# A change to a kernel

A Trainium2 kernel in raw Bass. Each change is traced through the code before it is run; then its result is given, and at the end why.

## The inputs

From the reference program:

~~~python
kernel_name = 'mk_gnn_preln_d2_gnn_r8_fe1c5e'
~~~

The reference program's inputs, by name, type and shape:

~~~text
x: float32 [6250, 128]
src: int32 [206250]
dst: int32 [206250]
edge_attr_128: float32 [206250, 128]
L0_gnn_W: float32 [128, 128]
L0_gnn_b: float32 [128]
L0_gnn_gamma: float32 [128]
L0_gnn_beta: float32 [128]
L1_gnn_u: float32 [64, 128]
L1_gnn_W1: float32 [384, 128]
L1_gnn_b1: float32 [128]
L1_gnn_W2: float32 [128, 128]
L1_gnn_b2: float32 [128]
L1_gnn_W3: float32 [128, 128]
L1_gnn_b3: float32 [128]
~~~

## The kernel

This version passes the check below. Parts that the changes do not touch are left out, as marked.

~~~python
import math
from contextlib import ExitStack
import concourse.bass as bass
from concourse import mybir
F32 = mybir.dt.float32
BF16 = mybir.dt.bfloat16
F16 = mybir.dt.float16
I32 = mybir.dt.int32
I16 = mybir.dt.int16
ALU = mybir.AluOpType
ACT = mybir.ActivationFunctionType
AX = mybir.AxisListType
P = 128
GT = 5
GE = GT * P
CG = 4
CT = CG * GT
W = 32
WT = 6
CP = CT * WT
WC = 96
R = 3
WN = 3
TS = 80
SPARES = 16
# ... lines 26 to 28 left out
def gnn_kernel(nc, x, src, dst, edge_attr, w_gcn, b_gcn, gamma, beta, u, w1, b1, w2, b2, w3, b3, out):
    N, D = x.shape
# ... lines 31 to 37 left out
    S = -(-E // (R * CT * P))
    STEPS = S
    GB = S * CG
# ... lines 41 to 43 left out
    AW = N + WC
# ... lines 45 to 63 left out
    with ExitStack() as ctx:
        def sb(name, shape, dt=F32, scope=ctx):
            return scope.enter_context(nc.sbuf_tensor(name, shape, dt))
        def bank(name, shape, scope):
            return scope.enter_context(nc.psum_tensor(name, shape, F32))
# ... lines 69 to 79 left out
        acc = sb("acc", [P, 2, AW])
        rel = sb("rel", [P, R, GT, GB], I16)
# ... lines 82 to 85 left out
        slot_now = sb("slot_now", [P, R, S])
# ... lines 87 to 91 left out
        iota_c = sb("iota_c", [P, WC])
# ... lines 93 to 127 left out
        before = sb("before", [P, GC + 1])
# ... lines 129 to 191 left out
        def gather_spares(pool, bounded, spare_in):
            pool.wait_ge(bounded, 1)
            pool.indirect_dma_start(spare_raw[:], None, src_elements,
                                    bass.IndirectOffsetOnAxis(ap=spare_int[:], axis=0)).then_inc(spare_in, 16)
        def turn_bases(pe, ps_base, bounded, based):
            pe.wait_ge(bounded, 1)
            pe.transpose(ps_base[0:1, 0:SPARES], spare[:, WN + 1:WN + 2], ident[0:SPARES, 0:SPARES]).then_inc(based, 1)
# ... lines 199 to 208 left out
        def turn_spares(pe, ps_keys, ps_lows, keyed, turned_back):
            pe.wait_ge(keyed, 1)
            pe.transpose(ps_keys[:, 0:SPARES], spare_keys[:], ident[0:SPARES, 0:SPARES])
            pe.transpose(ps_lows[:, 0:SPARES], spare_lows[:], ident[0:SPARES, 0:SPARES]).then_inc(turned_back, 1)
# ... lines 213 to 231 left out
        hot_ready, counted, low_made, placed_deg, deg_step = (
            sem(f"deg_{n}", degree) for n in "hot counted low_made placed step".split())
        BATCHES = CC // DB
        def make_hot(v, b):
# ... lines 236 to 239 left out
            v.tensor_tensor(hot[b % HOTS][:], offsets.unsqueeze(2).to_broadcast(whole),
                            iota_deg[:].unsqueeze(1).to_broadcast(whole), ALU.is_equal).then_inc(hot_ready, 1)
# ... lines 242 to 276 left out
        with ExitStack() as scope:
# ... lines 278 to 295 left out
            in_chunk = sb("in_chunk", [GB, CG], scope=scope)
            of_chunk = sb("of_chunk", [GB, S], scope=scope)
            by_slot = sb("by_slot", [GB, R, CG, W], scope=scope)
            by_count = sb("by_count", [GB, R, WT, CG, GT], scope=scope)
# ... lines 300 to 304 left out
            turn = [bank(f"turn{k}", [P, 8, P], scope) for k in range(2)]
            ps_turn = [turn[k][:, 0:BC, :].rearrange("p b f -> p (b f)") for k in range(2)]
            ps_lin = [turn[k][:, BC:2 * BC, :].rearrange("p b f -> p (b f)") for k in range(2)]
            ps_rows_t = bank("ps_rows_t", [P, 8, P], scope)
            low_rows = ps_rows_t[0:1, 0:BC, :].rearrange("a b f -> a (b f)")[:, 0:R * GB]
            high_rows = ps_rows_t[0:1, BC:2 * BC, :].rearrange("a b f -> a (b f)")[:, 0:R * GB]
            ps_x = bank("ps_x", [P, 512], scope)
            ps_y = bank("ps_y", [P, 512], scope)
# ... lines 313 to 325 left out
            assert BATCHES == 9
# ... lines 327 to 329 left out
            assert FB % X_PARTS == 0
            x_in = [sem(f"x_in{k}", scope) for k in range(X_PARTS + 1)]
            with nc.Block() as block:
                @block.sync
                def _(sp):
# ... lines 335 to 344 left out
                    for k, vec in enumerate((b_gcn, gamma, beta, b1, b2)):
# ... lines 346 to 348 left out
                    sp.dma_start(xs[0:TAILN, FB, :], x[FB * P:N, :]).then_inc(x_in[X_PARTS], 16)
# ... lines 350 to 362 left out
                def _(pool):
# ... lines 364 to 372 left out
                    for first, fill in ((last, NOWHERE), (last + OVER, 0.0), (last + GE, NOWHERE)):
                        ins = pool.affine_select(out=pen[:], in_=pen[:], compare_op=ALU.is_ge, fill=fill,
                                                 base=first - 1, pattern=[[-1, GE]], channel_multiplier=-GE)
                        link(ins)
                    pool.sem_inc(pen_ok, 1)
                    for target, pattern, base in (
                            (iota_c, [[1, WC]], 0), (iota_w, [[1, W]], 0), (iota_deg, [[1, WT], [0, CT]], 0),
                            (slot_row, [[0, CG], [1, W]], 0), (deg_row, [[1, WT], [0, CT]], 0)):
# ... lines 381 to 386 left out
                    for r in range(R):
                        whole = [GB, CG, W]
                        pool.tensor_tensor(by_slot[:, r], in_chunk[:].unsqueeze(2).to_broadcast(whole),
                                           lim[:, r:r + 1].unsqueeze(2).to_broadcast(whole), ALU.mult)
                    for r in range(R):
                        whole = [GB, WT, CG, GT]
                        ins = pool.tensor_tensor(by_count[:, r].rearrange("p n c t -> p n (c t)")
                                                 .rearrange("p n (c t) -> p n c t", t=GT),
                                                 in_chunk[:].unsqueeze(1).unsqueeze(3).to_broadcast(whole),
                                                 tile_min[:, r, :].unsqueeze(1).unsqueeze(1).to_broadcast(whole), ALU.mult)
# ... lines 397 to 422 left out
                    pool.memset(acc[:, 1, :], 0.0)
                    pool.wait_ge(consts, CONSTS)
                @block.vector
                def _(v):
# ... lines 427 to 430 left out
                    v.tensor_reduce(in_chunk[:], ident[0:GB, 0:GB].rearrange("p (n g) -> p g n", g=CG), AX.X, ALU.add)
                    v.tensor_reduce(of_chunk[:], ident[0:GB, 0:GB].rearrange("p (n g) -> p n g", g=CG), AX.X,
                                    ALU.add).then_inc(chosen, 1)
                    v.wait_ge(counting, 1)
                    v.tensor_copy(iota_node[:], count_row[0:CP, 0:P].unsqueeze(2).to_broadcast([CP, P, S]))
                    link(v.tensor_copy(iota_key[:], count_row[:].unsqueeze(2).to_broadcast([P, KEYS, 2])))
# ... lines 437 to 440 left out
                    v.tensor_reduce(tile_min[:], edge_f[:].rearrange("g r (t e) -> g r t e", t=GT), AX.X, ALU.min)
                    link(v.tensor_reduce(tile_max[:], raw_d[:].rearrange("g r (t e) -> g r t e", t=GT), AX.X, ALU.max))
# ... lines 443 to 450 left out
                    v.scalar_tensor_tensor(out=lim[:, 2 * R:], in0=widest[:, 0:1], scalar=float(W),
                                           in1=widest[:, 1:2], op0=ALU.mult, op1=ALU.max).then_inc(lims, 1)
                    for r in range(R):
                        v.tensor_tensor(drow[:, r, :].rearrange("g (t e) -> g t e", t=GT),
                                        edge_f[:, r, :].rearrange("g (t e) -> g t e", t=GT),
                                        tile_min[:, r, :].unsqueeze(2).to_broadcast([GB, GT, P]), ALU.subtract)\
# ... lines 457 to 474 left out
                    v.tensor_reduce(chunk_row[:, 0, :], low_rows.rearrange("a (c g) -> a c g", g=CG), AX.X, ALU.min)\
                     .then_inc(chunks_ok, 1)
                    v.tensor_reduce(chunk_row[:, 1, :], high_rows.rearrange("a (c g) -> a c g", g=CG), AX.X, ALU.max)
# ... lines 478 to 505 left out
                    def bn_part(c):
                        v.wait_ge(lin_saved, c + 1)
                        return v.bn_stats(bstats[:, c, :], h_t[:, c * NC:min(N, (c + 1) * NC)])
# ... lines 509 to 545 left out
                def _(act):
                    def save_turn(k):
                        act.wait_ge(turned, k + 1)
                        if k < R:
                            act.copy(drel[:, k * GB:(k + 1) * GB].rearrange("p g t -> p t g"), turn[k % 2][:, 0:GT, 0:GB])\
                               .then_inc(turn_read, 1)
                        else:
                            act.copy(rel[:, k - R], turn[k % 2][:, 0:GT, 0:GB]).then_inc(turn_read, 1)
# ... lines 554 to 564 left out
                    for c in range(CHUNKS + 1):
# ... lines 566 to 571 left out
                        if c >= 1:
                            k = c - 1
                            act.wait_ge(lin_ready, k + 1)
                            act.activation(h_t[:, k * NC:min(N, (k + 1) * NC)],
                                           ps_lin[k % 2][:, 0:min(N, (k + 1) * NC) - k * NC], ACT.Identity,
# ... lines 577 to 580 left out
                def _(pe):
                    def turn_rows(k):
# ... lines 583 to 586 left out
                        for t in range(GT):
                            ins = pe.transpose(turn[k % 2][:, t, 0:GB], rows.rearrange(order, t=GT)[:, t, :],
# ... lines 589 to 653 left out
        span = nc.values_load(span_int[0:1, 0:1], min_val=0, max_val=N * W)
        chunk_span = nc.values_load(span_int[0:1, 1:2], min_val=0, max_val=N)
        degree_passes = nc.snap(span // (W * WT) + 1)
        chunk_passes = nc.snap(chunk_span // WC + 1)
        with ExitStack() as scope:
            ps_tally = bank("ps_tally", [P, 512], scope)
            ps_degree = bank("ps_degree", [P, 512], scope)
            with nc.If(degree_passes > 1):
                with nc.Fori(1, degree_passes):
# ... lines 663 to 669 left out
                    with nc.Block() as block:
# ... lines 671 to 684 left out
                        def _(pe):
                            for b in range(BATCHES):
                                pe.wait_ge(hot_ready, b + 1)
                                with pe.Fori(0, DB) as c:
                                    pe.matmul(ps_tally[0:CP, bass.ds(c + b * DB, 1)],
                                              hot[b % HOTS][:, bass.ds(c, 1)].rearrange("p c n t -> p (c n t)"),
                                              ones_col[:], start=True, stop=True).then_inc(counted, 1)
                            for r in range(R):
# ... lines 693 to 696 left out
                                with pe.Fori(int(r == 0), S - int(r == R - 1)) as c:
                                    pe.matmul(ps_degree[:, 0:NB],
                                              low_hot[r][:, :, bass.ds(c, 1)].rearrange("p n c -> p (n c)"),
                                              block_hot[:, r, :, bass.ds(c, 1)].rearrange("p n c -> p (n c)"),
# ... lines 701 to 705 left out
        attr = sb("attr", [P, R * CG, GE])
# ... lines 707 to 712 left out
        x_again = attr[:].rearrange("p g e -> p (g e)")[:, 0:NB * P].rearrange("p (b f) -> p b f", f=P)
# ... lines 714 to 716 left out
        def load_attr(sp, a, groups):
            c, r = divmod(a, R)
            first = (r * GB + c * CG) * GE
            sp.dma_start(attr[:, r * CG:r * CG + groups, :],
                         edge_attr[first:first + groups * GE, :].rearrange("(g p t) f -> p g (t f)", p=P, t=GT))\
              .then_inc(attr_in[r], 16)
        KEY_BATCHES = -(-MC // KB)
        with ExitStack() as scope:
            scaled = sb("scaled", [P, CHUNKS, NC], scope=scope)
            spare_shift, spare_hot = (sb(n, [P, GC, SPARES], scope=scope) for n in ("spare_shift", "spare_hot"))
# ... lines 727 to 737 left out
            ps_rows = [bank(f"ps_rows{k}", [P, BC, P], scope) for k in range(ROWS)]
            ps_self = [bank(f"ps_self{k}", [P, NC], scope) for k in range(2)]
            ps_plan = bank("ps_plan", [P, 512], scope)
            ps_keys, ps_lows = (bank(n, [P, KB * P], scope) for n in ("ps_keys", "ps_lows"))
# ... lines 742 to 759 left out
            def held(b):
                return min(KB, MC - b * KB)
            with nc.Block() as block:
                @block.gpsimd
                def _(pool):
# ... lines 765 to 768 left out
                    def gather_sources(k):
# ... lines 770 to 772 left out
                        pool.indirect_dma_start(src_raw[:, k, :], None, src_elements,
                                                bass.IndirectOffsetOnAxis(ap=begin_int[:, k:k + 1], axis=0))\
# ... lines 775 to 783 left out
                    pool.memset(acc[:, 0, NB * P:], 0.0)
                @block.tensor
                def _(pe):
# ... lines 787 to 803 left out
                    def turn_keys(b):
# ... lines 805 to 809 left out
                        for k in range(held(b)):
# ... lines 811 to 854 left out
                def _(act):
# ... lines 856 to 870 left out
                    def save_low(b):
# ... lines 872 to 874 left out
                        act.copy(low_16[:, b % 2, 0:held(b), :], low_int[:, b % 2, 0:held(b), :]).then_inc(lows_ok, 1)
                    def save_keys(b):
                        n = min(held(b) * P, MAIN - b * KB * P)
                        part = slice(b * KB * P, b * KB * P + n)
                        act.wait_ge(keys_turned, b + 1)
                        act.copy(key[:, part], ps_keys[:, 0:n])
                        act.copy(src_lo[:, part], ps_lows[:, 0:n]).then_inc(keys_saved, 1)
# ... lines 882 to 898 left out
                def _(v):
# ... lines 900 to 906 left out
                    v.memset(h_t[:, N:], 0.0)
# ... lines 908 to 921 left out
                    link(v.tensor_tensor(begins[:], inner[:], plan_cum.unsqueeze(1).to_broadcast([P, WN + 1, GC]), ALU.add))
                    link(v.tensor_scalar(begins[:], begins[:], float(E), None, ALU.min))
                    v.tensor_copy(begin_int[:], begins[:, 0, :]).then_inc(begins_ok, 1)
                    link(v.tensor_tensor(sizes[:], begins[:, 1:, :],
                                         begins[:, 0, :].unsqueeze(1).to_broadcast([P, WN, GC]), ALU.subtract))
                    link(v.tensor_scalar(sizes_int[:, 0, :], sizes[:, WN - 1, :], float(P - 1), None, ALU.add))
                    v.tensor_scalar(sizes_16[:], sizes[:, :, 0:MC].unsqueeze(3).to_broadcast([P, WN, MC, 2]), FAR, None,
# ... lines 929 to 933 left out
                    def mark(n):
                        whole = [P, MC, P // 2, 2]
                        return v.tensor_tensor(passed[:, n].rearrange("p k (r b) -> p k r b", b=2),
                                               iota_edge.rearrange("p (r b) -> p r b", b=2).unsqueeze(1).to_broadcast(whole),
                                               sizes_16[:, n].unsqueeze(2).to_broadcast(whole), ALU.is_ge)
                    def count_spares():
                        v.wait_ge(before_ready, 1)
                        link(v.tensor_copy(before[:], plan_before))
                        link(v.tensor_scalar(span_row[:, 2:3], before[0:1, GC:], -0.75, float(W * WT) / SPARES, ALU.add, ALU.mult))
                        link(v.tensor_tensor(span_row[:, 3:4], span_row[:, 2:3], span_row[:, 0:1], ALU.max))
                        v.tensor_copy(more_int[:], span_row[:, 3:4])
                    def split_sources(b):
                        n = held(b)
# ... lines 947 to 992 left out
                def _(sp):
                    for a in range(R):
                        load_attr(sp, a, CG)
                    sp.dma_start(w1_sb[:], w1.rearrange("(k p) n -> p k n", p=P)).then_inc(mlp_in, 16)
                    sp.dma_start(w2_sb[:], w2).then_inc(mlp_in, 16)
                    sp.dma_start(w3_sb[:], w3).then_inc(mlp_in, 16)
                    sp.dma_start(b3_rows[:], b3.rearrange("(a n) -> a n", a=1).to_broadcast([P, P])).then_inc(mlp_in, 16)
        more = nc.values_load(more_int[0:1, 0:1], min_val=0, max_val=N * W)
        passes = nc.snap(more // (W * WT) + 1)
        OCT = 8
        QUAD = 4
        OCTS = TS // OCT
# ... lines 1005 to 1024 stand in the diff
            return OCTS * s if s <= SHORT else OCTS * (s - 1) + SPARES // OCT
        def first_tile(s):
            return MAIN if s == SHORT else TS * (s - (s > SHORT))
        with ExitStack() as scope:
# ... lines 1029 to 1041 stand in the diff
                "last_in spare_added").split())
            (spares_chosen, spares_summed, spares_bounded, spares_based, spare_in, spares_keyed, spares_turned) = (
                sem(f"pass_{n}", scope) for n in (
                "spares_chosen spares_summed spares_bounded spares_based spare_in spares_keyed spares_turned").split())
            pass_scratch = [counts_sb[k][:].rearrange("p h s -> p (h s)")[:, 0:2 * GC * SPARES].bitcast(F32)
                            .rearrange("p (k j) -> p k j", j=SPARES) for k in range(2)]
            pass_bank = [ps_counts[k][:].rearrange("p a b -> p (a b)") for k in range(2)]
            with nc.Fori(0, passes) as slot_pass:
                with nc.If(slot_pass > 0):
                    with nc.Block() as block:
                        @block.sync
                        def _(sp):
                            for s in (summed, last_in, x_loaded, *attr_in):
                                sp.sem_clear(s)
                            for a in range(R):
                                load_attr(sp, a, CG)
                        @block.tensor
                        def _(pe):
                            for s in (hots, built, saved, taken, spares_chosen, spares_keyed):
# ... lines 1061 to 1066 left out
                        def _(pool):
                            pool.dma_reset()
                            for s in (attr_hots, sums_saved, place_hots, placed, added,
# ... lines 1070 to 1074 left out
                    with nc.Block() as block:
# ... lines 1076 to 1085 left out
                        def _(v):
                            link = chained(v, pass_step)
                            v.tensor_scalar(iota_w[:], iota_w[:], float(W), None, ALU.add)
                            v.memset(key[:, 0:MAIN], NOWHERE)
                            v.tensor_scalar(slot_node[:], slot_node[:], float(W), None, ALU.add)
                            link(v.tensor_scalar(before[:], before[:], -float(SPARES), None, ALU.add))
# ... lines 1092 to 1097 left out
                with nc.Fori(0, chunk_passes) as chunk_pass:
                    with nc.If(chunk_pass > 0):
                        with nc.Block() as block:
                            @block.sync
                            def _(sp):
                                for s in (summed, last_in, x_loaded, *attr_in):
                                    sp.sem_clear(s)
                                for a in range(R):
                                    load_attr(sp, a, CG)
                            @block.tensor
                            def _(pe):
                                for s in (hots, built, saved, taken):
# ... lines 1110 to 1114 left out
                            def _(pool):
                                pool.dma_reset()
                                for s in (attr_hots, sums_saved, place_hots, placed, added,
# ... lines 1118 to 1120 left out
                            def _(v):
# ... lines 1122 to 1124 left out
                                v.tensor_scalar(slot_now[:], slot_now[:], -float(WC), None, ALU.add)
                                link(v.tensor_scalar(starts[:], starts[:], float(WC), None, ALU.add))
                                v.tensor_scalar(starts_int[:], starts[:], float(N), None, ALU.min)
                    with nc.Block() as block:
                        @block.sync
                        def _(sp):
                            for a in range(R, CC):
                                c, r = divmod(a, R)
                                sp.wait_ge(summed, a - R + 1)
                                groups = min(CG, FULL - r * GB - c * CG)
                                for g in range(groups, CG):
                                    sp.dma_start(attr[:, r * CG + g, :], attr_last).then_inc(last_in, 16)
                                if groups < CG:
                                    sp.wait_ge(last_in, 16 * (CG - groups))
                                load_attr(sp, a, groups)
                            sp.wait_ge(summed, CC)
                            for c in range(CHUNKS - 1):
                                sp.dma_start(x_again[:, c * BC:(c + 1) * BC, :], x_full[:, c * BC:(c + 1) * BC, :])\
                                  .then_inc(x_loaded, 16)
                            sp.wait_ge(x_loaded, 16 * (CHUNKS - 1))
                        @block.gpsimd
# ... lines 1146 to 1154 stand in the diff
                            def save_quad(s, k):
                                n = quads_before(s) + k
                                act.wait_ge(built, n + 1)
                                if k == 0 and s >= 2:
                                    act.wait_ge(multiplied, s - 1)
                                act.copy(counts_sb[s % 2][:].rearrange("p h (n t) -> p h n t", n=WN)
# ... lines 1161 to 1190 stand in the diff
                            base_regs = [v.alloc_register(f"base{j}") for j in range(SPARE_ADDS)]
                            def make_oct(s, b):
                                n = octs_before(s) + b
                                if n >= 2:
                                    v.wait_ge(built, 2 * (n - 1))
                                first = first_tile(s) + b * OCT
                                tiles = slice(first, first + OCT)
                                whole = [P, OCT // 2, P, 2]
                                v.tensor_tensor(lo_hot[:, n % 2],
                                                src_lo[:, tiles].rearrange("p (b c) -> p b c", c=2).unsqueeze(2)
                                                .to_broadcast(whole),
                                                iota_lo[:].unsqueeze(1).to_broadcast(whole), ALU.is_equal)
                                whole = [P, OCT // 2, KEYS, 2]
                                v.tensor_tensor(key_hot[:, n % 2],
                                                key[:, tiles].rearrange("p (b c) -> p b c", c=2).unsqueeze(2)
                                                .to_broadcast(whole),
                                                iota_key[:].unsqueeze(1).to_broadcast(whole), ALU.is_equal)\
# ... lines 1208 to 1224 stand in the diff
                                    v.wait_ge(taken, s)
                                new = ps_product[s % 2][:, 0:SLOTS].rearrange("p (n t) -> p t n", n=WN)
                                mine = acc[:, 0, first_tile(s) * WN:(first_tile(s) + TS) * WN].rearrange("p (t n) -> p t n", n=WN)
                                v.scalar_tensor_tensor(out=mine, in0=new, scalar=UNSCALE, in1=mine, op0=ALU.mult, op1=ALU.add)\
                                 .then_inc(taken, 1)
                            def take_spares():
                                v.wait_ge(multiplied, SHORT + 1)
# ... lines 1232 to 1245 stand in the diff
                                for j in range(SPARE_ADDS):
                                    if first + j >= 1:
                                        v.wait_ge(spare_added, first + j)
                                    start = v.snap(base_regs[j], min_val=0, max_val=N)
                                    win = acc[:, 0, bass.ds(start, WN)]
                                    v.tensor_tensor(win, win, spare_sums[:, first + j, :], ALU.add)\
# ... lines 1252 to 1299 stand in the diff
                                quad, c = divmod(q, QUAD)
                                if c == 0 and not (first and quad < 2):
                                    pe.wait_ge(saved, quads + quad - 1)
                                if q % OCT == 0:
                                    pe.wait_ge(hots, octs + q // OCT + 1)
                                held, pair = q // OCT % 2, q % OCT // 2
                                ins = pe.matmul(ps_counts[quad % 2][:, c, 0:KEYS], lo_hot[:, held, pair, :, q % 2],
                                                key_hot[:, held, pair, :, q % 2], start=True, stop=True)
                                if c == QUAD - 1:
                                    ins.then_inc(built, 1)
                            def multiply(side, parts, tiles=TS):
                                product = ps_product[side][:, 0:tiles * WN].rearrange("p (n t) -> p n t", n=WN)
                                counts = counts_sb[side][:].rearrange("p h (n t) -> p h n t", n=WN)[:, :, :, 0:tiles]
                                for part in parts:
                                    h, low = divmod(part, 2)
                                    ins = pe.matmul(ps_product[side][:, 0:SLOTS] if tiles == TS else product, table_sb[:, h, low, :],
                                                    counts_sb[side][:, h, :] if tiles == TS else counts[:, h], start=(part == 0),
# ... lines 1317 to 1343 stand in the diff
                                quads, octs = ((quads_before(s), octs_before(s)) if like >= 5 else (s * QUADS, s * OCTS))
                                for q in range(TS):
# ... lines 1346 to 1352 stand in the diff
                                        if LAG <= q < LAG + QUICK:
                                            multiply(1 - side, QUICK_PART[q - LAG], SPARES)
                                    elif q >= LAG and not first:
# ... lines 1356 to 1395 stand in the diff
                            with pe.Fori(2, (STEPS - 1) // 2) as i:
                                step(i, 1, 3)
                                step(i, 0, 4)
# ... lines 1399 to 1407 stand in the diff
            def ring(name):
                return sb(name, [P, 2, NC], scope=scope)
            xs = x_again
            stats = sb("stats2", [P, NB, 6], scope=scope)
            mean, var, rstd, shift = (sb(n, [P, NB], scope=scope) for n in ("mean2", "var2", "rstd2", "shift2"))
            relu_ring, h2_ring, h2t_ring, z1_ring, z2_ring, y_ring, x3_ring = (
                ring(n) for n in ("relu_ring", "h2_ring", "h2t_ring", "z1_ring", "z2_ring", "y_ring", "x3_ring"))
            ps_turn, ps_h2, ps_3 = ([bank(f"ps_{n}{k}", [P, NC], scope) for k in range(2)] for n in ("t", "h", "three"))
            ps_1, ps_2 = (bank(f"ps_{n}", [P, NC], scope) for n in ("one", "two"))
            (zeroed, b1u_done, b1u_ok, conv_turned, relu_ready, x1_ready, dve_step, var_ok, root_ok, norm_ok, h2_ready,
# ... lines 1418 to 1433 left out
            with nc.Block() as block:
                @block.sync
                def _(sp):
                    sp.wait_ge(zeroed, 1)
                    sp.dma_start(xs[0:TAILN, FB, :], x[FB * P:N, :]).then_inc(tail_in, 16)
                    for c in range(CHUNKS):
# ... lines 1440 to 1443 left out
                        else:
                            sp.dma_start(out[FB * P:N, :], rows_of[0:TAILN, 0, :]).then_inc(y_out[c % 2], 16)
# ... lines 1446 to 1448 left out
                def _(pool):
                    pool.memset(xs[:, FB, :], 0.0).then_inc(zeroed, 1)
                    for s in SLOTS_ALL:
# ... lines 1452 to 1457 left out
                        if M3_AT <= s < CHUNKS + M3_AT:
# ... lines 1459 to 1464 left out
                            pool.tensor_tensor(slot(x3_ring, c).rearrange("p (b f) -> p b f", b=width(c)),
                                               xs[:, c * BC:c * BC + width(c), :],
                                               b3_rows[:].unsqueeze(1).to_broadcast([P, width(c), P]), ALU.add)\
# ... lines 1468 to 1573 left out
                def _(pe):
                    def turn_sums(c):
                        if c >= 2:
                            pe.wait_ge(relu_ready, c - 1)
                        for k in range(width(c)):
                            b = c * BC + k
                            ins = pe.transpose(ps_turn[c % 2][:, k * P:(k + 1) * P], acc[:, 0, b * P:(b + 1) * P], ident[:])
# ... lines 1581 to 1586 left out
                    for s in range(0, CHUNKS + M3_AT):
# ... lines 1588 to 1604 left out
                        if M1_AT <= s < CHUNKS + M1_AT:
# ... lines 1606 to 1609 left out
                            pe.matmul(ps_1[:, 0:n], w1_sb[:, 1, :], acc[:, 1, c * NC:c * NC + n], start=True, stop=False)
# ... lines 1611 to 1628 left out
def kernel(**inputs):
# ... lines 1630 to 1635 left out
    for name in _INS:
        a = _np.ascontiguousarray(inputs[name])
        arrays[f"in_{name}_dram"] = a
        args.append(nc.dram_tensor(f"in_{name}_dram", a.shape, _mybir.dt.from_np(a.dtype), kind="ExternalInput").ap())
    for i, (shape, dtype) in enumerate(_OUTS):
        dt = _mybir.dt.from_np(_np.dtype(dtype))
        args.append(nc.dram_tensor(f"out_{i}_dram", shape, dt, kind="ExternalOutput").ap())
# ... lines 1643 to 1646 left out
~~~

## The check

Each version is built for the chip and then run in the instruction-level simulator with its race detector on. The run must end, and the outputs must be finite and agree with the reference within bounds. A version can fail by a data race, a semaphore race, a deadlock, NaN or inf, wrong values, a read of memory that it has not written, or a refusal by the build. The simulator fills memory that was never written with NaN and refuses most reads of bytes that still belong to an earlier tile.

## Change 1, to the kernel above

~~~diff
--- before.py
+++ after.py
@@ -1005,20 +1005,17 @@
         QUADS = TS // QUAD
         LAG = 4
         SLOTS = TS * WN
-        WIN = SLOTS
         PART = [range(2 * NB * j // TS, 2 * NB * (j + 1) // TS) for j in range(TS)]
-        SUM_AT = {q: (j, tiles) for j, places in enumerate(((6, 15), (32, 41), (58, 67)))
-                  for q, tiles in zip(places, (range(0, 3), range(3, GT)))}
+        SUM_AT, SHORT_SUM_AT, LAST_SUM_AT = 24, 10, 56
+        PLACE_AT, SHORT_PLACE_AT, LAST_PLACE_AT = 40, 15, 72
         PARTS = 2 * NB
         SHORT = STEPS - 2
         SHORT_PART = [range(PARTS * j // (SPARES - LAG), PARTS * (j + 1) // (SPARES - LAG)) for j in range(SPARES - LAG)]
-        SHORT_SUM_AT = {1: (0, range(0, 3)), 2: (0, range(3, GT)), 5: (1, range(0, 3)), 6: (1, range(3, GT)),
-                        10: (2, range(0, 3)), 11: (2, range(3, GT))}
         QUICK = 40
         QUICK_PART = [range(PARTS * j // QUICK, PARTS * (j + 1) // QUICK) for j in range(QUICK)]
         SPARE_ADDS = 8
         PLACES = R * S
-        assert WIN >= SLOTS and WIN + 2 * WC <= 512 and TS % (2 * OCT) == 0 and SPARES == 2 * OCT == 2 * SPARE_ADDS
+        assert SLOTS <= 512 and R * WC <= 512 and R * P <= 512 and TS % (2 * OCT) == 0 and SPARES == 2 * OCT == 2 * SPARE_ADDS
         def quads_before(s):
             return QUADS * s if s <= SHORT else QUADS * (s - 1) + SPARES // QUAD
         def octs_before(s):
@@ -1029,13 +1026,14 @@
             counts_sb = [sb(f"counts_sb{k}", [P, NB, SLOTS], F16, scope) for k in range(2)]
             lo_hot = sb("lo_hot", [P, 2, OCT // 2, P, 2], BF16, scope)
             key_hot = sb("key_hot", [P, 2, OCT // 2, KEYS, 2], BF16, scope)
-            attr_hot = sb("attr_hot", [P, 2, GT, CG, W], scope=scope)
-            place_hot = sb("place_hot", [P, 2, WC], scope=scope)
-            sums_sb = sb("sums_sb", [P, P], scope=scope)
+            attr_hot = sb("attr_hot", [P, R, GT, CG, W], scope=scope)
+            place_hot = sb("place_hot", [P, R, WC], scope=scope)
+            sums_sb = sb("sums_sb", [P, R, P], scope=scope)
             spare_sums = sb("spare_sums", [P, SPARES, WN], scope=scope)
             ps_counts = [bank(f"ps_counts{k}", [P, QUAD, 256], scope) for k in range(2)]
             ps_product = [bank(f"ps_product{k}", [P, 512], scope) for k in range(2)]
             ps_sums = bank("ps_sums", [P, 512], scope)
+            ps_place = bank("ps_place", [P, 512], scope)
             (pass_step, hots, built, saved, multiplied, taken, attr_hots, summed, sums_saved, place_hots, placed, added,
              last_in, spare_added) = (sem(n, scope) for n in (
                 "pass_step hots built saved multiplied taken attr_hots summed sums_saved place_hots placed added "
@@ -1146,9 +1144,9 @@
                         def _(pool):
                             for n in range(PLACES):
                                 s, kind = divmod(n, R)
-                                if n >= 2:
-                                    pool.wait_ge(placed, n - 1)
-                                pool.tensor_scalar(place_hot[:, n % 2, :], iota_c[:], slot_now[:, kind, s:s + 1], None,
+                                if n >= R:
+                                    pool.wait_ge(placed, n - R + 1)
+                                pool.tensor_scalar(place_hot[:, n % R, :], iota_c[:], slot_now[:, kind, s:s + 1], None,
                                                    ALU.is_equal).then_inc(place_hots, 1)
                         @block.scalar
                         def _(act):
@@ -1161,30 +1159,17 @@
                                          [:, :, :, k * QUAD:(k + 1) * QUAD],
                                          ps_counts[n % 2][:, :, 0:KEYS].rearrange("p t (h n) -> p h n t", n=WN))\
                                    .then_inc(saved, 1)
-                            def save_sums(s, j):
-                                a = s * R + j
-                                act.wait_ge(summed, a + 1)
-                                if a >= 1:
-                                    act.wait_ge(placed, a)
-                                act.copy(sums_sb[:], ps_sums[:, 0:P]).then_inc(sums_saved, 1)
+                            def save_sums(s):
+                                act.wait_ge(summed, R * (s + 1))
+                                if s >= 1:
+                                    act.wait_ge(placed, R * s)
+                                act.copy(sums_sb[:].rearrange("p j f -> p (j f)"), ps_sums[:, 0:R * P]).then_inc(sums_saved, 1)
                             for s in range(STEPS):
-                                if s == SHORT:
-                                    save_quad(s, 0)
-                                    save_sums(s, 0)
-                                    save_quad(s, 1)
-                                    save_sums(s, 1)
-                                    save_quad(s, 2)
-                                    save_quad(s, 3)
-                                    save_sums(s, 2)
-                                    continue
-                                for k in range(QUADS):
+                                sum_at = SHORT_SUM_AT if s == SHORT else LAST_SUM_AT if s > SHORT else SUM_AT
+                                for k in range(SPARES // QUAD if s == SHORT else QUADS):
+                                    if k == sum_at // QUAD:
+                                        save_sums(s)
                                     save_quad(s, k)
-                                    if k == 5:
-                                        save_sums(s, 0)
-                                    if k == 11:
-                                        save_sums(s, 1)
-                                    if k == 17:
-                                        save_sums(s, 2)
                         @block.vector
                         def _(v):
                             regs = [[v.alloc_register(f"start{k}_{j}") for j in range(R)] for k in range(2)]
@@ -1208,17 +1193,15 @@
                                  .then_inc(hots, 1)
                             def make_attr_hot(a):
                                 s, r = divmod(a, R)
-                                if a >= 2:
-                                    v.wait_ge(summed, a - 1)
+                                if a >= R:
+                                    v.wait_ge(summed, a - R + 1)
                                 whole = [P, GT, CG, W]
-                                v.tensor_tensor(attr_hot[:, a % 2], rel[:, r, :, s * CG:(s + 1) * CG].unsqueeze(3)
+                                v.tensor_tensor(attr_hot[:, r], rel[:, r, :, s * CG:(s + 1) * CG].unsqueeze(3)
                                                 .to_broadcast(whole),
                                                 iota_w[:].unsqueeze(1).unsqueeze(1).to_broadcast(whole),
                                                 ALU.is_equal).then_inc(attr_hots, 1)
                             def take_product(s):
                                 v.wait_ge(multiplied, s + 1)
-                                v.wait_ge(added, min(PLACES - 1, 3 * s + 5))
-                                v.wait_ge(placed, min(PLACES, 3 * s + 6))
                                 if s > SHORT:
                                     v.wait_ge(spare_added, SPARES)
                                 if s >= 1:
@@ -1232,14 +1215,16 @@
                                 v.wait_ge(taken, SHORT)
                                 new = ps_product[SHORT % 2][:, 0:SPARES * WN].rearrange("p (n t) -> p t n", n=WN)
                                 v.tensor_scalar(spare_sums[:], new, UNSCALE, None, ALU.mult).then_inc(taken, 1)
-                            def add(n, s, kind, side, window):
-                                v.wait_ge(placed, n + 1)
-                                if n >= 1:
-                                    v.wait_ge(added, n)
-                                start = v.snap(regs[s % 2][kind], min_val=0, max_val=N)
-                                win = acc[:, 1, bass.ds(start, WC)]
-                                new = ps_product[side][:, WIN + window * WC:WIN + (window + 1) * WC]
-                                v.tensor_tensor(win, win, new, ALU.add).then_inc(added, 1)
+                            def add(s):
+                                v.wait_ge(placed, R * (s + 1))
+                                for kind in range(R):
+                                    n = R * s + kind
+                                    if n >= 1:
+                                        v.wait_ge(added, n)
+                                    start = v.snap(regs[s % 2][kind], min_val=0, max_val=N)
+                                    win = acc[:, 1, bass.ds(start, WC)]
+                                    v.tensor_tensor(win, win, ps_place[:, kind * WC:(kind + 1) * WC], ALU.add)\
+                                     .then_inc(added, 1)
                             def add_spares(first):
                                 v.wait_ge(taken, SHORT + 1)
                                 v.load(base_regs, base_int[0:1, first:first + SPARE_ADDS])
@@ -1252,48 +1237,37 @@
                                      .then_inc(spare_added, 1)
                             def load_starts(s):
                                 v.load(regs[s % 2], starts_int[0:1, s, :])
-                            make_oct(0, 0)
-                            make_attr_hot(0)
+                            def make_attr_hots(s):
+                                for r in range(R):
+                                    make_attr_hot(R * s + r)
                             for s in range(STEPS):
+                                load_starts(s)
                                 if s == SHORT:
                                     make_oct(s, 0)
-                                    make_attr_hot(R * s + 1)
                                     make_oct(s, 1)
                                     take_product(s - 2)
-                                    add(3 * s - 1, s - 1, 2, s % 2, 0)
-                                    load_starts(s)
-                                    make_attr_hot(R * s + 2)
-                                    add(3 * s, s, 0, s % 2, 1)
-                                    make_attr_hot(R * s + 3)
-                                    add(3 * s + 1, s, 1, s % 2, 0)
                                     continue
                                 for b in range(OCTS):
-                                    if s + b >= 1:
-                                        make_oct(s, b)
-                                    if b == 1:
-                                        make_attr_hot(R * s + 1)
-                                    if b == 2:
-                                        if s >= 2:
-                                            take_product(s - 2)
-                                        if s >= 1:
-                                            add(3 * s - 1, s - 1, 2, s % 2, 0)
-                                    if b == 4:
-                                        make_attr_hot(R * s + 2)
-                                        load_starts(s)
-                                    if b == 5:
-                                        add(3 * s, s, 0, s % 2, 1)
-                                    if b == 7 and s < STEPS - 1:
-                                        make_attr_hot(R * s + 3)
-                                    if b == 8:
-                                        add(3 * s + 1, s, 1, s % 2, 0)
+                                    make_oct(s, b)
+                                    if s == 0 and b < R:
+                                        make_attr_hot(b)
+                                    if s > SHORT and b == 0:
+                                        make_attr_hots(s)
+                                    if s > SHORT and b == 1:
+                                        add(SHORT)
+                                    if s >= 2 and b == 2:
+                                        take_product(s - 2)
+                                    if s < SHORT and b == SUM_AT // OCT + 1:
+                                        make_attr_hots(s + 1)
+                                    if s < SHORT and b == PLACE_AT // OCT + 2:
+                                        add(s)
                                     if s > SHORT and b == 8:
                                         take_spares()
                                         add_spares(0)
                                     if s > SHORT and b == 9:
                                         add_spares(SPARE_ADDS)
-                            s = STEPS
-                            add(3 * s - 1, s - 1, 2, s % 2, 0)
-                            take_product(s - 1)
+                            add(STEPS - 1)
+                            take_product(STEPS - 1)
                         @block.tensor
                         def _(pe):
                             def build_tile(quads, octs, q, first):
@@ -1317,27 +1291,27 @@
                                                     stop=(part == 2 * NB - 1))
                                 if parts[-1] == 2 * NB - 1:
                                     ins.then_inc(multiplied, 1)
-                            def sum_attr(s, odd, j, tiles, first):
-                                held = (odd + j) % 2
-                                if tiles[0] == 0:
+                            def sum_attr(s, first):
+                                for j in range(R):
                                     pe.wait_ge(attr_hots, s * R + j + 1)
-                                    if not (first and j == 0):
-                                        pe.wait_ge(sums_saved, s * R + j)
+                                    if j == 0 and not first:
+                                        pe.wait_ge(sums_saved, s)
                                     pe.wait_ge(attr_in[j], s * 16 + 16)
-                                for t in tiles:
-                                    for g in range(CG):
-                                        ins = pe.matmul(ps_sums[g * W:(g + 1) * W, 0:P], attr_hot[:, held, t, g, :],
-                                                        attr[:, j * CG + g, t * P:(t + 1) * P],
-                                                        start=(t == 0), stop=(t == GT - 1))
-                                if tiles[-1] == GT - 1:
+                                    for t in range(GT):
+                                        for g in range(CG):
+                                            ins = pe.matmul(ps_sums[g * W:(g + 1) * W, j * P:(j + 1) * P],
+                                                            attr_hot[:, j, t, g, :],
+                                                            attr[:, j * CG + g, t * P:(t + 1) * P],
+                                                            start=(t == 0), stop=(t == GT - 1))
                                     ins.then_inc(summed, 1)
-                            def place(n, parity, side, window, first=False):
-                                pe.wait_ge(place_hots, n + 1)
+                            def place(s, first):
+                                pe.wait_ge(sums_saved, s + 1)
+                                pe.wait_ge(place_hots, s * R + R)
                                 if not first:
-                                    pe.wait_ge(added, n)
-                                pe.matmul(ps_product[side][:, WIN + window * WC:WIN + (window + 1) * WC],
-                                          sums_sb[:], place_hot[:, parity, :], start=True, stop=True)\
-                                  .then_inc(placed, 1)
+                                    pe.wait_ge(added, s * R)
+                                for j in range(R):
+                                    pe.matmul(ps_place[:, j * WC:(j + 1) * WC], sums_sb[:, j, :], place_hot[:, j, :],
+                                              start=True, stop=True).then_inc(placed, 1)
                             def step(i, odd, like):
                                 s, first = i * 2 - odd, like == 0
                                 side = odd
@@ -1346,7 +1320,6 @@
                                     build_tile(quads, octs, q, first)
                                     if q == LAG and not first:
                                         pe.wait_ge(saved, quads)
-                                        pe.wait_ge(added, s * 3 - 1)
                                         if like >= 3:
                                             pe.wait_ge(taken, s - 2)
                                     if like >= 5:
@@ -1356,40 +1329,25 @@
                                         multiply(1 - side, PART[q - LAG])
                                     if q < LAG and 2 <= like < 5:
                                         multiply(side, PART[TS - LAG + q])
-                                    if q in SUM_AT:
-                                        sum_attr(s, odd, *SUM_AT[q], first)
-                                    if q == 7 and not first:
-                                        pe.wait_ge(sums_saved, s * R)
-                                        place(s * 3 - 1, (odd + 1) % 2, side, 0)
-                                    if q == 28:
-                                        pe.wait_ge(sums_saved, s * R + 1)
-                                        place(s * 3, odd, side, 1, first)
-                                    if q == 52:
-                                        pe.wait_ge(sums_saved, s * R + 2)
-                                        place(s * 3 + 1, (odd + 1) % 2, side, 0)
+                                    if q == (LAST_SUM_AT if like >= 5 else SUM_AT):
+                                        sum_attr(s, first)
+                                    if q == (LAST_PLACE_AT if like >= 5 else PLACE_AT):
+                                        place(s, first)
                             def short_step():
-                                s, odd, side = SHORT, SHORT % 2, SHORT % 2
+                                s, side = SHORT, SHORT % 2
                                 for q in range(SPARES):
                                     build_tile(quads_before(s), octs_before(s), q, False)
                                     if q < LAG:
                                         multiply(side, PART[TS - LAG + q])
                                     if q == LAG:
                                         pe.wait_ge(saved, quads_before(s))
-                                        pe.wait_ge(added, s * 3 - 1)
                                         pe.wait_ge(taken, s - 2)
                                     if q >= LAG:
                                         multiply(1 - side, SHORT_PART[q - LAG])
-                                    if q in SHORT_SUM_AT:
-                                        sum_attr(s, odd, *SHORT_SUM_AT[q], False)
-                                    if q == 3:
-                                        pe.wait_ge(sums_saved, s * R)
-                                        place(s * 3 - 1, (odd + 1) % 2, side, 0)
-                                    if q == 8:
-                                        pe.wait_ge(sums_saved, s * R + 1)
-                                        place(s * 3, odd, side, 1)
-                                    if q == 13:
-                                        pe.wait_ge(sums_saved, s * R + 2)
-                                        place(s * 3 + 1, (odd + 1) % 2, side, 0)
+                                    if q == SHORT_SUM_AT:
+                                        sum_attr(s, False)
+                                    if q == SHORT_PLACE_AT:
+                                        place(s, False)
                             assert PART[0][0] == 0 and STEPS % 2
                             for s in range(3):
                                 step((s + 1) // 2, s % 2, s)
@@ -1399,9 +1357,6 @@
                             short_step()
                             step((STEPS - 1) // 2, 0, 5)
                             s, side = STEPS, STEPS % 2
-                            pe.wait_ge(sums_saved, R * s)
-                            pe.wait_ge(taken, s - 1)
-                            place(3 * s - 1, (side + 1) % 2, side, 0)
                             pe.wait_ge(saved, quads_before(s))
                             multiply(1 - side, range(PARTS))
         with ExitStack() as scope:
~~~

### Trace

1. The diff, in order.
   - Constants: `WIN` goes. `SUM_AT`/`PLACE_AT` become integers 24/40 (short step 10/15, last step 56/72). The assert becomes `SLOTS <= 512 and R * WC <= 512 and R * P <= 512`.
   - Buffers: `attr_hot` and `place_hot` go from 2 to R=3 slots, `sums_sb` becomes `[P, R, P]`, and a new bank `ps_place` is added.
   - Pool: place_hot slot is `n % R`, with wait `placed >= n - R + 1`.
   - Scalar: one `save_sums(s)` per step; `sums_saved` now counts steps.
   - Vector: `make_attr_hot` uses slot r; `take_product` loses its `added` and `placed` waits; `add(s)` does three windows; the schedule is rearranged and `load_starts` moves to the step top.
   - Tensor: `sum_attr(s)` does three groups and `place(s)` three matmuls; `added` waits at LAG go; the tail loses `sums_saved`, `taken` and the last place.

2. Space and shapes. PSUM: `ps_counts` is [P,4,256] fp32, 4 KiB, two banks each, so four; `ps_product` two, `ps_sums` one, `ps_place` one. That is 8 banks of 2 KiB, exactly the 16 KiB per partition; the banks printed earlier belong to other `ExitStack` scopes. The assert gives 240, 288 and 384, and 80 % 16 = 0. SBUF growth is 2560 + 384 + 1024 = 3968 bytes per partition; the total cannot be formed from the printed lines. The ACT copy is [P,384] to [P,384]. No printed use of `WIN` remains.

3. ps_sums accumulation. Does the start for j=1 damage j=0? Within one j, groups g occupy partitions 32g to 32g+31, one quadrant each, columns 128j to 128j+127. The Trainium skill's PSUM page says the start flag clears written bits over the bank and quadrants but leaves data. Group j is finished (t=4) before j+1 starts on the in-order tensor queue, so the j=0 sums stay as data. In `ps_place` each matmul is a complete group at its own 96 columns. Both survive.

4. ps_sums and sums_sb handshake. PE at j=0 does `wait_ge(sums_saved, s)`, skipped only for s=0. ACT waits `summed >= R * (s + 1)`: 3 for s=0, 6 for s=1, so it reads the bank only after all three groups. ACT overwrites `sums_sb` after `placed >= R * s`, that is after place(s-1); PE reads after `sums_saved >= s + 1`. Each direction has a wait, and no two engines meet in the bank.

5. ps_place handshake. DVE `add(s)` waits `placed >= 3(s+1)`, so all three windows are written before any read. PE `place(s)` waits `added >= 3s`, so all three earlier windows are consumed. Overlapping windows in `acc[:, 1]` are chained by `v.wait_ge(added, n)`. Window j pairs `place_hot[:, j]` (slot_now kind j, since n % 3 = kind) with `regs[s % 2][j]`, the same kind. Ordered and consistent.

6. attr_hot and place_hot slots. `make_attr_hot(a)` for a=3 waits `summed >= 1`, the release of slot 0; for a=7 it waits 5, the second group of step 1, the last reader of slot 1. Pool n=3 waits `placed >= 1`. Coverage: s=0 makes a=0..2 at b=0..2; each s < SHORT makes s+1 at b=4, reaching SHORT; the last step makes its own at b=0. The order of a is unbroken, so `attr_hots >= 3s + j + 1` counts truly.

7. Is there a cycle in an ordinary step? DVE at b=4 waits for sum_attr(s), which PE issues after building q=24; that needs oct 3, made already. PE quad 6 needs saved through quad 4. ACT saves quads 0 to 5, then `save_sums` (k == 6) after q=24, then quad 6. PE at q=32 needs quad 6 saved, which follows. DVE at b=7 has octs up to 7; place(s) at q=40 needs oct 5, `sums_saved` from before quad 6, and `added >= 3s` from the previous step. No cycle.

8. Short and last steps. With SHORT = STEPS-2, PE sums at q=10: hots for SHORT came in step SHORT-1. ACT goes quads 0, 1, `save_sums`, 2, 3. PE at q=12 needs two quads saved; place at q=15 needs add(SHORT-1), done at b=7 of that step. DVE then makes oct 0 of the last step, waits for sum_attr(SHORT), makes oct 1, and adds SHORT. The last step sums at q=56; ACT saves before quad 14; PE's q=56 needs only quads 0 to 12. Place at q=72 needs add(SHORT), at b=1. DVE's last add follows its octs. It drains.

9. Registers. `load_starts(s)` now precedes all octs. add(SHORT) runs during the last step after `load_starts(STEPS-1)`; the parities differ, so its set is intact. add(s-2) was issued a step earlier. The load at s=0 reads `starts_int` from an earlier block; does the block end suffice? The passing code reads `more_int` by `values_load` just after the block whose vector stream writes it unlinked, and Pool reads `slot_now` across the same block edge as its first work, so the block edge carries that order.

10. The removed waits on ps_product. The `added`/`placed` waits guarded windows in columns 240 to 431 of that bank; no window lives there now. `take_product` still waits `multiplied`, and PE at LAG waits `taken >= s - 2`, covering the bank's last reader, product s-3.

11. The removed tail wait `taken >= s - 1`. The final multiply writes bank (STEPS-1)%2 = 0, last read by `take_product(STEPS-3)` at b=2 of the last step. PE's LAG wait there gives only taken >= STEPS-3, which is products up to STEPS-4. Is the read unordered? At b=8 DVE `take_spares` waits `taken >= SHORT` = STEPS-2, which is precisely that take's completion. Oct 9 is made afterwards, and PE at q=72 waits `hots` for oct 9 before reaching the tail. The chain of semaphores holds.

12. Loads and passes. Sync reloads `attr` for a after `summed >= a - R + 1`, one increment per j as before. PE waits `attr_in[j] >= 16s + 16`. Clears of `sums_saved`, `placed`, `added` and `summed` keep their printed places between blocks; the omitted remainder is not altered.

13. Weighing. No printed line breaks an order or a value. The riskiest access is the tail multiply into `ps_product[0]` without its `taken` wait, closed by `v.wait_ge(taken, SHORT)` followed by oct 9. The residual doubt is 3968 more bytes of SBUF. The forecast is a pass.

Verdict before the run: it passes the check (chance of passing: 85 in 100).

### Result

The version passed the check. It also gave the right result on a Trainium2 chip.

## Why change 1 passed

A near version failed with a data race:

~~~text
PsumBankConflict: PSUM bank conflict (core 0): DVE READ(ps_place) and the earlier PE WRITE(ps_place) both use PSUM bank 7, partitions 0-31, and nothing orders them: the earlier instruction is PE instruction #6649 and engine DVE is only synchronized with PE instructions through #6647.
Prior Instruction I-7611 :  PE Matmult out=[dt.float32@ps_place_set+192:[[512, 128], [1, 96]]] in=[dt.float32@place_hot_set+192:[[288, 128], [1, 96]], dt.float32@sums_sb_set+256:[[384, 128], [1, 128]]] start_tensor_calc=True stop_tensor_calc=True tile_size=(128, 128) tile_position=(0, 0)  update:S[placed]++1
[cut]
~~~

From that version to this one:

~~~diff
--- before.py
+++ after.py
@@ -1217,7 +1217,7 @@
                                 v.tensor_scalar(spare_sums[:], new, UNSCALE, None, ALU.mult).then_inc(taken, 1)
                             def add(s):
+                                v.wait_ge(placed, R * (s + 1))
                                 for kind in range(R):
                                     n = R * s + kind
-                                    v.wait_ge(placed, n + 1)
                                     if n >= 1:
                                         v.wait_ge(added, n)
~~~

The easiest place to break is the new bank `ps_place`. `place(s)` issues three matmuls into columns `j * WC:(j + 1) * WC`, each with `.then_inc(placed, 1)`, and VectorE reads the same three windows in `add(s)`. The windows are disjoint in columns, but they lie in one bank and on the same partitions. The PSUM page of the Trainium skill gives the deciding rule: TensorE writes and VectorE reads must be kept apart by bank and quadrant, not by address.

`v.wait_ge(placed, R * (s + 1))`, placed before the loop, lets the first read start only after all three matmuls of the step have completed. In the other direction, `pe.wait_ge(added, s * R)` holds the next step's writes until the earlier windows have been read.

The near version waited inside the loop for `placed, n + 1`. For kind 0 that is `R * s + 1`, which one matmul meets. The message fits: VectorE is synchronized only through PE #6647, likely window 0, while #6649 writes `ps_place_set+192`, which is window 2 (2 × 96). The message as printed, which is cut, does not give the reader's offset; the window 0 read is the likely one. The near version on a chip: not run. By the skill page, an overlap there would raise `PSUM_COLLISION`.

The trace in hindsight. The forecast was right. Step 5 decided it: `add(s)` waits for `placed >= 3(s+1)`, "so all three windows are written before any read". It did not say that the shared bank, and not only the bytes, makes the full count necessary.

Step 9 is false in "add(s-2) was issued a step earlier": for a step before `SHORT`, `add(s)` is issued inside step s, so add(s-2) is issued two steps before `load_starts(s)`. The register set is still free.

Step 13 names the tail multiply as riskiest; the near run shows the `placed` wait as a place that does break. The doubt in step 2 about 3968 more bytes of SBUF is settled: the kernel built and ran. Step 12 rests partly on left-out lines.

To carry over. When several matmul outputs are packed into one PSUM bank on the same partitions and another engine reads them, check that its first read waits for the last of these matmuls that no wait holds back until the read is done, not only for the one that wrote its own columns.
